# A change to a kernel

A Trainium2 kernel in raw Bass. Each change is traced through the code before it is run; then its result is given, and at the end why.

## The inputs

The reference program's inputs, by name, type and shape:

~~~text
L0_attn_a_x: float32 [8, 512, 128]
L0_attn_a_Wq: float32 [128, 128]
L0_attn_a_Wk: float32 [128, 128]
L0_attn_a_Wv: float32 [128, 128]
L0_attn_a_Wo: float32 [128, 128]
L0_attn_b_W_attn: float32 [384, 128]
L0_attn_b_W_out: float32 [128, 128]
L0_ffn_Ws: float32 [128, 8]
L0_ffn_bs: float32 [8]
L0_ffn_Wg: float32 [8, 128, 344]
L0_ffn_Wu: float32 [8, 128, 344]
L0_ffn_Wd: float32 [8, 344, 128]
L1_attn_a_Wk: float32 [128, 1024]
L1_attn_a_Wv: float32 [128, 1024]
L1_attn_a_Wq: float32 [128, 1024]
L1_attn_a_Wbeta: float32 [128, 16]
L1_attn_a_Wout: float32 [1024, 128]
L1_attn_b_Wq: float32 [128, 128]
L1_attn_b_Wk: float32 [128, 128]
L1_attn_b_Wv: float32 [128, 128]
L1_attn_b_Wp: float32 [128, 128]
L1_attn_b_bp: float32 [128]
L1_attn_b_rel_embed: float32 [256, 128]
L1_ffn_gate_w: float32 [8, 128]
L1_ffn_down_w: float32 [8, 64, 128]
L1_ffn_down_b: float32 [8, 64]
L1_ffn_up_w: float32 [8, 128, 64]
L1_ffn_up_b: float32 [8, 128]
~~~

## The kernel

This version passes the check below. Parts that the changes do not touch are left out, as marked.

~~~python
from contextlib import ExitStack
import concourse.bass as bass
from concourse import mybir
F32 = mybir.dt.float32
BF16 = mybir.dt.bfloat16
ACT = mybir.ActivationFunctionType
ALU = mybir.AluOpType
AX = mybir.AxisListType
P = 128
T = 512
NT = T // P
H = 16
HD = P // H
DM = 64
NC2 = H * DM // P
E = 8
EPS = 1e-5
MASKED = -1e30
Q_PART = [0, 1, 2, 0, 1, 0]
K_PART = [0, 0, 0, 1, 1, 2]
SLOTS = len(Q_PART)
KROWS = SLOTS * HD
G4 = 4
NG = H // G4
BLOCKS = [(0, 0), (0, 1), (0, 2), (0, 3), (1, 1), (1, 2), (1, 3), (3, 3), (2, 2), (2, 3)]
SLOT = {b: n for n, b in enumerate(BLOCKS)}
COLS = len(BLOCKS) * P
JOBS = [[0], [1, 3], [2]]
JOB_AT = [0, 512, 1024]
JOB_N = [512, 512, 256]
C_JOBS = [[0], [1], [2, 3]]
C_AT = [0, 512, 896]
C_N = [512, 384, 384]
C_COL = [0, 512, 896, 1152]
ROWS4 = 3 * G4
JOBS4 = ROWS4 * NG
LEAD = 16
BELOW = HD + 1
LAYERS = ["attn_a", "moe_1", "attn_b", "moe_2", "lin_attn", "adapter_1", "rel_attn", "adapter_2"]
def build(nc, a_x, a_wq, a_wk, a_wv, a_wo, b_wattn, b_wout, m_ws, m_bs, m_wg, m_wu, m_wd,
          l_wk, l_wv, l_wq, l_wbeta, l_wout, r_wq, r_wk, r_wv, r_wp, r_bp, r_rel,
          d_gate, d_dw, d_db, d_uw, d_ub, out):
    B = a_x.shape[0]
    F = m_wg.shape[2]
    FT = [(j * P, min(P, F - j * P)) for j in range((F + P - 1) // P)]
    NF = len(FT)
    BN = d_dw.shape[1]
    KD = E * BN // P
    assert (a_x.shape[1], a_x.shape[2]) == (T, P) and r_rel.shape[0] == 2 * P and 2 * BN == P
    with ExitStack() as ctx:
        def sb(name, shape, dt=F32):
            return ctx.enter_context(nc.sbuf_tensor(name, shape, dt))
        def sem(name):
            return ctx.enter_context(nc.semaphore(name))
# ... lines 55 to 63 left out
        before = sb("before", [P, E, E])
# ... lines 65 to 99 left out
        WORK = 29736
        work = sb("work", [P, WORK])
        def part(at, shape, dt=F32):
# ... lines 103 to 115 left out
        NSTAGE = 3 + 1 + 4 + 2 + KD + KD
        stage, at = part(0, [NSTAGE, P])
        stage_qk, at = part(at, [2, P])
        stage_gate, at = part(at, [P])
        rel_res, at = part(at, [2 * P])
        q_st, at = part(0, [H // 2, T], BF16)
        k_st, at = part(at, [H // 2, T], BF16)
        ring_at = at
        res, at = part(ring_at, [2, T])
        k_parts, at = part(at, [3, T], BF16)
        q_parts, at = part(ring_at + 3072, [3, T + 2], BF16)
        qk_part = lambda w, n: (q_parts[:, n, 1:T + 1], k_parts[:, n, :])[w]
        q4, at4 = part(0, [NG, T])
        k4, at4 = part(at4, [NG, T])
        prob4, at4 = part(at4, [2, G4, COLS])
        summed, at4 = part(at4, [2, T])
        max_tile, at4 = part(at4, [2, NT, G4 * 32])
        rden4, at4 = part(at4, [2, NT, G4])
        IC = 16
        q_masked0, _ = part(ring_at, [2, IC, NT * H], BF16)
        q_masked1, at = part(ring_at + 2 * T + 3 * T // 2, [2, IC, NT * H], BF16)
# ... lines 137 to 140 left out
        sc, at = part(at2, [H, len(BLOCKS), P])
        r_neg_max, at = part(at, [2, NT])
        r_rden, at = part(at, [2, NT, G4])
        silu, at = part(0, [2, T])
        hidden, at = part(at, [2, NF, T])
        lg, at = part(at, [NT, E])
        gt, at = part(at, [NT, E, E])
        eq, at = part(at, [NT, E, E])
        rank, at = part(at, [NT, E])
        top, at = part(at, [NT])
        lgd, at = part(at, [NT, E])
        ex, at = part(at, [NT, E])
        mix, at = part(at, [NT, E])
        tot, at = part(at, [NT])
        l_qT, at = part(0, [NC2, T])
        l_kT, at = part(at, [NC2, T])
        l_k, at = part(at, [NT, H * DM])
        l_v, at = part(at, [NT, H * DM])
        l_vk, at = part(at, [NT, H * DM])
        l_sq, at = part(at, [2, T])
        l_sqk, at = part(at, [2, 512])
        l_wt, at = part(at, [2, 2, NT, P])
        l_st, at = part(at, [2, NT - 1, P])
        l_tmp, at = part(at, [2, NT, P])
        l_beta, at = part(at, [NT, H])
        l_ssum, at = part(at, [2, NT, H])
        l_rec, at = part(at, [2, NT, H])
        l_inv, at = part(at, [2, NT, H])
        pooled, at = part(0, [1])
        pool_rep, at = part(at, [P])
        d_hid, at = part(at, [KD, T])
        d_up, at = part(at, [KD, P])
        d_lg, at = part(at, [E])
        d_negm, at = part(at, [1])
        d_ex, at = part(at, [E])
        d_z, at = part(at, [1])
        d_gt, at = part(at, [E, E])
        d_eq, at = part(at, [E, E])
        d_rank, at = part(at, [E])
        d_w, at = part(at, [E])
        d_s, at = part(at, [1])
        d_w4, at = part(at, [KD])
        d_wT, at = part(at, [P])
        psum = ctx.enter_context(nc.psum_tensor("banks", [P, 8, 512], F32))
        def bank(n):
            return psum[:, n, :]
# ... lines 187 to 205 left out
        p_qk = sem("attn_padded_products")
        p_st = sem("attn_padded_columns")
        p_v = sem("attn_value_products")
        s_zero = sem("attn_max_zeroed")
# ... lines 210 to 307 left out
        CONSTS = 5 + 2 * SLOTS + 1 + G4 + 4
        ROW_JOBS = [(3, 2, 0), (2, 3, 0), (0, 3, 3 * P), (1, 4, 0)]
# ... lines 310 to 332 left out
        def _(sp):
# ... lines 334 to 342 left out
            def turn(b, last):
                if not last:
                    sp.wait_ge(x_done, 2)
                    sp.dma_start(x_next[:, :, :], x_rows[b + 1]).then_inc(x_in, 16)
                sp.wait_ge(x_done, 16)
                sp.dma_start(out_rows[b], x[:, :, :]).then_inc(x_out, 16)
                sp.wait_ge(ended, 4)
                sp.sem_clear(turn_sems)
                sp.nop().then_inc(started, 1)
                sp.wait_ge(x_out, 16 * b + 16)
                if not last:
                    sp.nop().then_inc(x_free, 1)
            with sp.Fori(0, B - 1) as b:
                turn(b, False)
            turn(B - 1, True)
        def column_head(c):
            return (c + 2) % G4
        def pad_bank(i):
            return 3 + i % 4
        def pool_norm(eng, n):
            for t, done in ((0, 8), (2, 12)):
                eng.wait_ge(normed, 12 * n + done)
                eng.tensor_tensor(rstd[:, t:t + 2], rstd[:, t:t + 2], half[:, 0:1].to_broadcast([P, 2]),
                                  ALU.pow).then_inc(rstd_ok, 1)
        def pool_attn(eng, n):
            for c in range(JOBS4):
                G, hh, j = c // ROWS4, column_head(c), c % ROWS4 // G4
                eng.wait_ge(s_exp, JOBS4 * n + c + 1)
                v = prob4[:, G % 2, hh, C_COL[j]:C_COL[j] + P]
                if j == 2:
                    v = bass.AP(v.tensor, v.offset, [list(v.ap[0]), [C_COL[3] - C_COL[2], 2], [1, P]])
                eng.affine_select(out=v, in_=v, compare_op=ALU.is_ge, fill=0.0, base=0,
                                  pattern=[[0, 2], [1, P]] if j == 2 else [[1, P]],
                                  channel_multiplier=-1).then_inc(s_keep, 1)
        def mask_q(eng, c, n):
            src = q_parts[:, n, 0:T].rearrange("p (t i) -> p i t", t=NT)[:, IC * c:IC * c + IC, :]
            return eng.tensor_tensor(q_masked[c % 2][:, n, :, :].rearrange("p i (t h) -> p i t h", t=NT),
                                     src.unsqueeze(3).to_broadcast([P, IC, NT, H]),
                                     head_of[:, :].unsqueeze(1).unsqueeze(1).to_broadcast([P, IC, NT, H]),
                                     ALU.mult)
        def pool_rel(eng):
            def mask(c):
                if c % 2 == 0:
                    return
                if c == 1:
                    eng.wait_ge(r_shift, 1)
                    eng.wait_ge(a_lo, 2)
                else:
                    eng.wait_ge(r_rel_ok, 2 * (IC // 8) * (c - 1))
                mask_q(eng, c, 1).then_inc(r_qmp, 1)
# ... lines 393 to 489 left out
        def spread_job(w, at):
            return 4 * (at // 2) + 2 * w + at % 2
        def wait_stacked(eng, w, at):
            if w == 0:
                eng.wait_ge(a_qst, at + 1)
            elif at < 2:
                eng.wait_ge(a_kst, at + 1)
            else:
                eng.wait_ge(a_ksa, at - 1)
        def spread_bank(i):
            return 4 + i % 4
        def act_norm(eng, n):
            half_T = T // 2
            for i in range(2):
                eng.wait_ge(xn_T, 2 * n + i + 1)
                cols = slice(half_T * i, half_T * i + half_T)
                m = eng.activation(xnT[:, cols], bank(6 + i)[:, cols], ACT.Copy)
            m.then_inc(xnT_ok, 1)
        def act_parts(eng, scale):
            eng.wait_ge(a_proj, 1)
            eng.activation(qk_part(0, 0), bank(0), ACT.Copy, scale=scale).then_inc(a_hi, 1)
            eng.wait_ge(a_proj, 2)
            eng.activation(qk_part(1, 0), bank(1), ACT.Copy).then_inc(a_hi, 1)
            for w in range(2):
                eng.wait_ge(a_res, w + 1)
                eng.activation(qk_part(w, 1), res[:, w, :], ACT.Copy).then_inc(a_mid, 1)
        def act_stack(eng, w, at):
            i = spread_job(w, at)
            eng.wait_ge(a_spread, i + 1)
            eng.activation((q_st, k_st)[w][:, at, :], bank(spread_bank(i)),
                           ACT.Copy).then_inc((a_qst, a_ksa)[w], 1)
        def group_columns(eng, n, G, bk):
            if n == 2:
                eng.wait_ge(a_pv, G4 * (G + 1))
            else:
                eng.wait_ge(s_pv, NG * n + G + 1)
            if G >= 1:
                eng.wait_ge(a_rows, NG * n + G)
            eng.activation(xnT[:, :], bank(bk), ACT.Copy).then_inc(a_cols, 1)
        def act_attn(eng, n, scale):
            for i in range(2 * NG):
# ... lines 531 to 533 left out
                else:
                    m = eng.activation(k4[:, i // 2, :], bank(pad_bank(i)), ACT.Identity, bias=k_one[:, 0:1])
                m.then_inc(p_st, 1)
            for c in range(JOBS4):
                G, hh, j = c // ROWS4, column_head(c), c % ROWS4 // G4
                if G >= 2 and c % ROWS4 == 0:
                    eng.wait_ge(s_pv, NG * n + G - 1)
                eng.wait_ge(s_col, JOBS4 * n + c + 1)
                eng.activation(prob4[:, G % 2, hh, C_AT[j]:C_AT[j] + C_N[j]], bank(3 + c % 3)[:, 0:C_N[j]],
                               ACT.Exp).then_inc(s_exp, 1)
                if G >= 1 and c % ROWS4 == 6:
                    group_columns(eng, n, G - 1, 6 + (G - 1) % 2)
            group_columns(eng, n, NG - 1, 6 + (NG - 1) % 2)
            eng.wait_ge(a_oT, n + 1)
            eng.activation(xnT[:, :], bank(0), ACT.Copy).then_inc(a_oTs, 1)
        def act_moe(eng, n):
            eng.wait_ge(m_lgd, n + 1)
            eng.activation(ex[:, :, :], lgd[:, :, :], ACT.Exp).then_inc(m_ex, 1)
            for i in range(E * NF):
                w = FT[i % NF][1]
                eng.wait_ge(m_g, E * NF * n + i + 1)
                if i >= 2:
                    eng.wait_ge(m_h, E * NF * n + i - 1)
                eng.activation(silu[0:w, i % 2, :], bank(i % 2)[0:w, :], ACT.Silu).then_inc(m_silu, 1)
        def act_lin(eng):
# ... lines 559 to 561 left out
            def value_rows(i):
                eng.wait_ge(l_vp, i + 1)
                half, t = i // NT, i % NT
                eng.activation(l_v[:, t, 512 * half:512 * half + 512], bank(2 + i % 2), ACT.Copy).then_inc(l_vr, 1)
# ... lines 566 to 580 left out
            def columns(c):
                eng.wait_ge(l_oT, c + 1)
                eng.activation(l_kT[:, c, :], bank(6 + c % 2), ACT.Copy).then_inc(l_oTs, 1)
            for c in range(NC2):
# ... lines 585 to 589 left out
                for r in range(2):
                    own = slice(DM * r, DM * r + DM)
                    i = eng.activation(l_st[own, c % 2, :, own],
                                       bank(2 + c % 2)[own, 0:(NT - 1) * P].rearrange("p (u d) -> p u d", d=P)[:, :, own],
                                       ACT.Copy)
                i.then_inc(l_sts, 1)
# ... lines 596 to 598 left out
            columns(NC2 - 1)
        def act_adapter(eng, n):
            eng.wait_ge(d_lgs, n + 1)
            eng.activation(d_ex[:, :], d_lg[:, :], ACT.Exp, bias=d_negm[:, 0:1],
                           accum_out=d_z[:, 0:1]).then_inc(d_exs, 1)
            for k in range(KD):
                eng.wait_ge(d_dn, KD * n + k + 1)
                eng.activation(d_hid[:, k, :], bank(k), ACT.Gelu, bias=down_b[:, k:k + 1]).then_inc(d_hs, 1)
            eng.wait_ge(d_wTp, n + 1)
            eng.activation(d_wT[0:E, :], bank(6)[0:E, 0:P], ACT.Copy).then_inc(d_wTs, 1)
        def act_rel(eng):
            act_parts(eng, float(HD) ** -0.5)
            act_stack(eng, 0, 0)
            act_stack(eng, 0, 1)
            for i in range(P // 8):
                q8 = slice(8 * i, 8 * i + 8)
                eng.wait_ge(r_rel_ok, 2 * i + 2)
                v = bank((2 * i + 1) % 4).rearrange("p (i t h) -> p h t i", i=8, t=NT)
                eng.activation(sc[:, :, 1:10:4, q8], v[:, :, 1:4, :], ACT.Copy)
                eng.activation(sc[:, :, 3, q8], v[:, :, 3, :], ACT.Copy).then_inc(r_odd, 1)
                eng.wait_ge(r_even, i + 1)
                v = bank((2 * i) % 4).rearrange("p (i t h) -> p h t i", i=8, t=NT)
                eng.activation(sc[:, :, 2:7:4, q8], v[:, :, 2:4, :], ACT.Copy).then_inc(r_late, 1)
                if i % 4 == 2 and i // 2 + 1 < H // 2:
                    act_stack(eng, 0, i // 2 + 1)
                    act_stack(eng, 0, i // 2 + 2)
                if i % 4 == 0 and i > 0:
                    act_stack(eng, 1, i // 2)
                    act_stack(eng, 1, i // 2 + 1)
            def exps(h):
                at = {0: 0, 1: P, 2: 3 * P, 3: 6 * P}
                if h >= 2:
                    eng.wait_ge(r_pT, 3 * (h - 1))
                for n, (t, bk, col) in enumerate(ROW_JOBS):
                    eng.wait_ge(r_max, 4 * h + (3 if n == 1 else n + 1))
                    eng.activation(r_prob[:, h % 2, at[t]:at[t] + (t + 1) * P],
                                   bank(bk)[:, col:col + (t + 1) * P], ACT.Exp,
                                   bias=r_neg_max[:, h % 2, t:t + 1]).then_inc(r_p, 1)
            def columns(h):
                for j in range(2):
                    eng.wait_ge(r_pT, 3 * h + j + 1)
                    if h >= 2:
                        eng.wait_ge(a_pv, h - 1)
                    eng.activation(r_probT[:, h % 2, JOB_AT[j]:JOB_AT[j] + JOB_N[j]],
                                   bank(5 + (3 * h + j) % 2)[:, 0:JOB_N[j]], ACT.Copy).then_inc(r_pTa, 1)
            for i in range(1, H + 3):
                if i - 3 >= G4 and (i - 3) % G4 == 0:
                    group_columns(eng, 2, (i - 3) // G4 - 1, 7)
                if 2 <= i <= H + 1:
                    columns(i - 2)
                if i <= H:
                    exps(i - 1)
            group_columns(eng, 2, NG - 1, 7)
            eng.wait_ge(a_oT, 3)
            eng.activation(xnT[:, :], bank(0), ACT.Copy).then_inc(a_oTs, 1)
        @block.scalar
        def _(eng):
            eng.wait_ge(weights, 6)
            with eng.Fori(0, B) as b:
                act_norm(eng, 0)
                act_attn(eng, 0, float(HD) ** -0.5)
                act_norm(eng, 1)
                act_moe(eng, 0)
                act_norm(eng, 2)
                act_attn(eng, 1, float(P) ** -0.5)
                act_norm(eng, 3)
                act_moe(eng, 1)
                act_norm(eng, 4)
                act_lin(eng)
                act_norm(eng, 5)
                act_adapter(eng, 0)
                act_norm(eng, 6)
                act_rel(eng)
                act_norm(eng, 7)
                act_adapter(eng, 1)
                eng.nop().then_inc(ended, 1)
                eng.wait_ge(started, b + 1)
        def pe_norm(eng, n):
            for t in range(NT):
                eng.wait_ge(xn_ok, 4 * n + t + 1)
                m = eng.transpose(bank(6 + t // 2)[:, P * t:P * t + P], xn[:, t, :], ident[:, :])
                if t % 2 == 1:
                    m.then_inc(xn_T, 1)
        def pe_project(eng, w):
            eng.wait_ge(xnT_ok, 7)
            eng.matmul(bank(0), w[:, 0, :], xnT[:, :], start=True, stop=True).then_inc(a_proj, 1)
            eng.matmul(bank(1), w[:, 1, :], xnT[:, :], start=True, stop=True).then_inc(a_proj, 1)
            for t in range(NT):
                m = eng.matmul(bank(2)[:, P * t:P * t + P], xnT[:, P * t:P * t + P], w[:, 2, :],
                               start=True, stop=True)
            m.then_inc(a_proj, 1)
        def pe_spread(eng, step):
            w2 = step % 2
            places = [2 * (step // 2), 2 * (step // 2) + 1]
            if step >= 2:
                wait_stacked(eng, w2, places[1] - 2)
            for x_part in range(3):
                if step < 2:
                    eng.wait_ge((a_hi, a_mid, a_lo)[x_part], w2 + 1)
                for at in places:
                    spread = (spread_q, spread_k)[w2][:, x_part, at].rearrange("p r s d -> p (r s d)")
                    m = eng.matmul(bank(spread_bank(spread_job(w2, at))), spread,
                                   qk_part(w2, x_part), start=(x_part == 0), stop=(x_part == 2))
                    if x_part == 2:
                        m.then_inc(a_spread, 1)
        def weigh_columns(eng, bk, h, p_cols):
            row = 32 * (h % G4)
            for s in range(NT):
                at = P * SLOT[(s, s)]
                m = eng.matmul(bank(bk)[row:row + HD + 1, P * s:T], values[:, s, h, :],
                               p_cols[:, h % 2, at:at + T - P * s], start=(s == 0), stop=(s == NT - 1))
            m.then_inc(a_pv, 1)
        def group_rows(eng, n, G, bk):
            eng.wait_ge(a_cols, NG * n + G + 1)
            for t in range(NT):
                m = eng.transpose(bank(bk)[:, P * t:P * t + P], xnT[:, P * t:P * t + P], ident[:, :])
            m.then_inc(a_rows, 1)
        def pe_out(eng, n, w_out, bias):
            eng.wait_ge(a_o, NG * (n + 1))
            for t in range(NT):
                m = eng.transpose(bank(0)[:, P * t:P * t + P], xn[:, t, :], ident[:, :])
            m.then_inc(a_oT, 1)
            out = [bank(1 + t // 2)[:, P * (t % 2):P * (t % 2) + P] for t in range(NT)]
            if bias is not None:
                for t in range(NT):
                    eng.matmul(out[t], ones_row, bias, start=(t % 2 == 0), stop=False, skip_group_check=True)
            eng.wait_ge(a_oTs, n + 1)
            for t in range(NT):
                m = eng.matmul(out[t], xnT[:, P * t:P * t + P], w_out, start=bias is None, stop=True,
                               skip_group_check=True)
                if t % 2 == 1:
                    m.then_inc(a_y, 1)
        def stacked(st, h, cols):
            r = h % 2
            return st[64 * r:64 * r + KROWS, h // 2, cols]
        def row_tiles(k):
            return ([3], [2], [1, 0])[k % ROWS4 // G4], k % G4
        def pe_attn(eng, n, w):
            def project(i):
                if i >= 4:
                    eng.wait_ge(p_st, 2 * NG * n + i - 3)
                for hh in range(G4):
                    h = G4 * (i // 2) + hh
                    w_h = padded_k[n][:, h, :] if i % 2 else spaced_q[n][:, BELOW * h:BELOW * h + 32]
                    m = eng.matmul(bank(pad_bank(i))[32 * hh:32 * hh + 32, :], w_h, xnT[:, :],
                                   start=True, stop=True)
                m.then_inc(p_qk, 1)
            def score_rows(k):
                G = k // ROWS4
                tiles, hh = row_tiles(k)
                if k % ROWS4 == 0:
                    eng.wait_ge(p_st, 2 * NG * n + 2 * G + 2)
                if k >= 3:
                    eng.wait_ge(s_max, JOBS4 * n + k - 2)
                own = slice(32 * hh, 32 * hh + 32)
                col = 0
                for t in tiles:
                    N = (t + 1) * P
                    m = eng.matmul(bank(k % 3)[:, col:col + N], q4[own, G, P * t:P * t + P], k4[own, G, 0:N],
                                   start=True, stop=True)
                    col += N
                m.then_inc(s_row, 1)
            def max_columns(G):
                eng.wait_ge(s_max, JOBS4 * n + ROWS4 * (G + 1))
                if G == 0:
                    eng.wait_ge(p_st, 2 * NG * (n + 1))
                if G >= 2:
                    eng.wait_ge(a_o, NG * n + G - 1)
                for t in range(NT):
                    m = eng.transpose(bank(6 + G % 2)[:, P * t:P * t + P],
                                      max_tile[:, G % 2, t, :], ident[:, :])
                m.then_inc(s_maxT, 1)
            def score_columns(c):
                G, hh = c // ROWS4, column_head(c)
                if c % ROWS4 == 0:
                    eng.wait_ge(s_shift, NG * n + G + 1)
                if c >= 3:
                    eng.wait_ge(s_exp, JOBS4 * n + c - 2)
                else:
                    eng.wait_ge(p_st, 2 * NG * (n + 1))
                own = slice(32 * hh, 32 * hh + 32)
                col = 0
                for s in C_JOBS[c % ROWS4 // G4]:
                    N = T - P * s
                    m = eng.matmul(bank(3 + c % 3)[:, col:col + N], k4[own, G, P * s:P * s + P],
                                   q4[own, G, P * s:T], start=True, stop=True)
                    col += N
                m.then_inc(s_col, 1)
            def weigh_group(G, keys):
                last = min(keys[-1], 2)
                eng.wait_ge(s_keep, JOBS4 * n + ROWS4 * G + G4 * (last + 1))
                eng.wait_ge(a_v, n + 1)
                for s in keys:
                    for hh in range(G4):
                        m = eng.matmul(bank(6 + G % 2)[32 * hh:32 * hh + 32, P * s:T],
                                       val_row[:, s, BELOW * (G4 * G + hh):BELOW * (G4 * G + hh) + 32],
                                       prob4[:, G % 2, hh, C_COL[s]:C_COL[s] + T - P * s],
                                       start=(s == 0), stop=(s == NT - 1))
                if keys[-1] == NT - 1:
                    m.then_inc(s_pv, 1)
            eng.wait_ge(xnT_ok, 2 * n + 1)
            project(0)
            project(1)
            for t in range(NT):
                m = eng.matmul(bank(7)[:, P * t:P * t + P], xnT[:, P * t:P * t + P], w[:, 0, :],
                               start=True, stop=True)
            m.then_inc(p_v, 1)
            for k in range(3):
                score_rows(k)
            for i in range(2, 2 * NG):
                project(i)
                score_rows(i + 1)
            for k in range(2 * NG + 1, JOBS4 + LEAD):
                if k < JOBS4:
                    score_rows(k)
                if k >= LEAD:
                    c = k - LEAD
                    G, at = c // ROWS4, c % ROWS4
                    score_columns(c)
                    if at == 7:
                        weigh_group(G, [0])
                    if at == 11:
                        weigh_group(G, [1])
                    if G >= 1 and at == 3:
                        weigh_group(G - 1, [2, 3])
                    if G >= 1 and at == 9:
                        group_rows(eng, n, G - 1, 6 + (G - 1) % 2)
                if k % ROWS4 == 2 and ROWS4 <= k < JOBS4 + 3:
                    max_columns(k // ROWS4 - 1)
            weigh_group(NG - 1, [2, 3])
            group_rows(eng, n, NG - 1, 6 + (NG - 1) % 2)
            pe_out(eng, n, w[:, 1, :], None)
        def pe_moe(eng, n):
            eng.wait_ge(experts_in, 16 * len(expert_loads))
            eng.wait_ge(xnT_ok, 2 * n + 2)
            for t in range(NT):
                m = eng.matmul(bank(6)[:, E * t:E * t + E], xnT[:, P * t:P * t + P], ws[:, :], start=True, stop=True)
            m.then_inc(m_logit, 1)
            def down(e):
                eng.wait_ge(m_h, NF * (E * n + e + 1))
                if e >= 2:
                    eng.wait_ge(m_acc, E * n + e - 1)
                for t in range(NT):
                    for j, (_, w) in enumerate(FT):
                        m = eng.matmul(bank(4 + e % 2)[:, P * t:P * t + P],
                                       hidden[0:w, e % 2, j, P * t:P * t + P], wd[0:w, e, j, :],
                                       start=(j == 0), stop=(j == NF - 1))
                m.then_inc(m_y, 1)
            for e in range(E):
                for j, (f0, w) in enumerate(FT):
                    i = NF * e + j
                    if i >= 2:
                        eng.wait_ge(m_silu, E * NF * n + i - 1)
                    eng.matmul(bank(i % 2)[0:w, :], wg[:, e, f0:f0 + w], xnT[:, :],
                               start=True, stop=True).then_inc(m_g, 1)
                    if i >= 2:
                        eng.wait_ge(m_h, E * NF * n + i - 1)
                    eng.matmul(bank(2 + i % 2)[0:w, :], wu[:, e, f0:f0 + w], xnT[:, :],
                               start=True, stop=True).then_inc(m_u, 1)
                if e >= 1:
                    down(e - 1)
            down(E - 1)
        def pe_lin(eng):
            eng.wait_ge(lin_in, 16 * len(lin_loads))
            eng.wait_ge(xnT_ok, 5)
            for t in range(NT):
                m = eng.matmul(bank(6)[:, H * t:H * t + H], xnT[:, P * t:P * t + P], wbeta[:, :],
                               start=True, stop=True)
            m.then_inc(l_bz, 1)
            def sum_squares(i):
                eng.wait_ge(l_sqr, i + 1)
                for t in range(NT):
                    at = H * t + 2 * i
                    m = eng.matmul(bank(5)[:, at:at + 2], l_sq[:, i % 2, P * t:P * t + P], pair_of[:, :],
                                   start=True, stop=True)
                m.then_inc(l_ss, 1)
            def key_rows(i):
                if i >= 2:
                    eng.wait_ge(l_kr, i - 1)
                half, t = i // NT, i % NT
                eng.wait_ge(l_qk, 2 * NT * (half + 1))
                for u in range(NT):
                    m = eng.transpose(bank(2 + i % 2)[:, P * u:P * u + P],
                                      l_kT[:, NT * half + u, P * t:P * t + P], ident[:, :])
                m.then_inc(l_pn, 1)
            for i in range(2 * NC2):
                if i >= 2:
                    eng.wait_ge(l_qk, i - 1)
                eng.matmul(bank(i % 2), (wq_l, wk_l)[i % 2][:, P * (i // 2):P * (i // 2) + P], xnT[:, :],
                           start=True, stop=True).then_inc(l_pq, 1)
                if i >= NC2 and i % 2 == 1:
                    key_rows((i - NC2) // 2)
                if i % 2 == 1:
                    sum_squares(i // 2)
            for i in range(NT, 2 * NT):
                key_rows(i)
            eng.wait_ge(l_kr, NC2)
            for i in range(NC2):
                if i >= 2:
                    eng.wait_ge(l_vr, i - 1)
                eng.matmul(bank(2 + i % 2), xnT[:, P * (i % NT):P * (i % NT) + P],
                           wv_l[:, 512 * (i // NT):512 * (i // NT) + 512],
                           start=True, stop=True).then_inc(l_vp, 1)
            def scores(c):
                if c >= 1:
                    eng.wait_ge(l_wts, 2 * c)
                else:
                    eng.wait_ge(l_qk, 2 * NC2)
                for t in range(NT):
                    for r in range(2):
                        m = eng.matmul(bank(r)[:, P * t:P * t + P], l_kT[64 * r:64 * r + 64, c, P * t:P * t + P],
                                       l_qT[64 * r:64 * r + 64, c, P * t:P * t + P], start=True, stop=True)
                        if t == NT - 1:
                            m.then_inc(l_sc, 1)
            def states(c):
                eng.wait_ge(l_vks, c + 1)
                if c >= 2:
                    eng.wait_ge(l_sts, c - 1)
                else:
                    eng.wait_ge(l_vr, NC2)
                for u in range(NT - 1):
                    m = eng.matmul(bank(2 + c % 2)[:, P * u:P * u + P], l_k[:, u + 1, P * c:P * c + P],
                                   l_vk[:, u + 1, P * c:P * c + P], start=True, stop=True)
                m.then_inc(l_stp, 1)
            def outputs(c):
                eng.wait_ge(l_wts, 2 * c + 2)
                eng.wait_ge(l_sums, c + 1)
                if c >= 2:
                    eng.wait_ge(l_ts, c - 1)
                else:
                    eng.wait_ge(l_ssc, 1)
                for t in range(NT):
                    o = bank(4 + c % 2)[:, P * t:P * t + P]
                    for r in range(2):
                        m = eng.matmul(o[:, DM * r:DM * r + DM], l_wt[:, c % 2, r, t, :],
                                       l_vk[:, t, P * c + DM * r:P * c + DM * r + DM],
                                       start=(r == 0), stop=(t == NT - 1 and r == 1), skip_group_check=True)
                    if t < NT - 1:
                        m = eng.matmul(o, l_qT[:, c, P * t:P * t + P], l_st[:, c % 2, t, :],
                                       start=False, stop=True, skip_group_check=True)
                m.then_inc(l_o, 1)
            def transposes(c):
                eng.wait_ge(l_os, c + 1)
                if c >= 2:
                    eng.wait_ge(l_oTs, c - 1)
                for t in range(NT):
                    m = eng.transpose(bank(6 + c % 2)[:, P * t:P * t + P], l_v[:, t, P * c:P * c + P], ident[:, :])
                m.then_inc(l_oT, 1)
            for c in range(NC2 + 3):
                if c < NC2:
                    scores(c)
                    states(c)
                if 1 <= c <= NC2:
                    outputs(c - 1)
                if c >= 3:
                    transposes(c - 3)
            eng.wait_ge(l_oTs, NC2)
            for t in range(NT):
                for c in range(NC2):
                    m = eng.matmul(bank(t // 2)[:, P * (t % 2):P * (t % 2) + P], l_kT[:, c, P * t:P * t + P],
                                   wout_l[:, c, :], start=(c == 0), stop=(c == NC2 - 1))
                if t % 2 == 1:
                    m.then_inc(l_y, 1)
        def pe_adapter(eng, n):
            eng.wait_ge(xnT_ok, (6, 8)[n])
            for k in range(KD):
                eng.matmul(bank(k), downT[:, k, :], xnT[:, :], start=True, stop=True).then_inc(d_dn, 1)
                if k == 0:
                    eng.wait_ge(d_pool, n + 1)
                    eng.matmul(bank(6)[:, 0:E], pool_rep[:, :], gateT[:, :], start=True,
                               stop=True).then_inc(d_gate_ok, 1)
            eng.wait_ge(d_ws, n + 1)
            eng.transpose(bank(6)[0:E, 0:P], d_w[:, :], ident[:, :]).then_inc(d_wTp, 1)
            eng.wait_ge(d_hs, KD * (n + 1))
            eng.wait_ge(d_ups, n + 1)
            for t in range(NT):
                o = bank(4 + t // 2)[:, P * (t % 2):P * (t % 2) + P]
                for k in range(KD):
                    m = eng.matmul(o, d_hid[:, k, P * t:P * t + P], d_up[:, k, :], start=(k == 0), stop=(k == KD - 1))
                if t % 2 == 1:
                    m.then_inc(d_y, 1)
                if t == 0:
                    eng.wait_ge(d_wTs, n + 1)
                    eng.matmul(bank(7)[:, 0:P], d_wT[0:E, :], up_b[:, :], start=True, stop=True).then_inc(d_bias, 1)
        def pe_rel(eng, w):
            pe_project(eng, w)
            eng.wait_ge(a_res, 2)
            eng.wait_ge(a_v, 3)
            pe_spread(eng, 0)
            pe_spread(eng, 1)
            for i in range(P // 8):
                for par in range(2):
                    k = 2 * i + par
                    if i >= 2:
                        eng.wait_ge((r_even, r_odd)[par], i - 1)
                    if i >= 2 and par == 0:
                        eng.wait_ge(r_late, i - 1)
                    c = 8 * i // IC
                    eng.wait_ge(r_qm, c + 1 + c // 2 + 1)
                    if c >= 1:
                        eng.wait_ge(r_qmp, (c + 1) // 2)
                    for q in range(8 * i, 8 * i + 8):
                        first = (P * par - q) % (2 * P)
                        for n, (rp, qp) in enumerate([(0, 0), (0, 1), (1, 0)]):
                            m = eng.matmul(bank(k % 4)[:, 64 * (q % 8):64 * (q % 8) + 64],
                                           relT[:, rp, first:first + P], q_masked[c % 2][:, qp, q % IC, :],
                                           start=(n == 0), stop=(n == 2))
                    m.then_inc(r_rel_ok, 1)
                if i % 2 == 1 and i // 2 + 2 < H // 2:
                    pe_spread(eng, i // 2 + 2)
            def qk(h, j):
                k = 3 * h + j
                if k >= 2:
                    eng.wait_ge(r_sum, k - 1)
                else:
                    eng.wait_ge(r_even, P // 8)
                    eng.wait_ge(r_late, P // 8)
                    eng.wait_ge(r_odd, P // 8)
                    wait_stacked(eng, 0, H // 2 - 1)
                    wait_stacked(eng, 1, H // 2 - 1)
                col = 0
                for s in JOBS[j]:
                    N = T - P * s
                    eng.matmul(bank(k % 2)[:, col:col + N], stacked(k_st, h, slice(P * s, P * s + P)),
                               stacked(q_st, h, slice(P * s, T)), start=True, stop=False)
                    m = eng.matmul(bank(k % 2)[:, col:col + P], identb[:, :], mask_kq[:, :],
                                   start=False, stop=True)
                    col += N
                m.then_inc(r_main, 1)
            def rows(h):
                eng.wait_ge(r_sum, 3 * (h + 1))
                for i, (t, bk, col) in enumerate(ROW_JOBS):
                    if h >= 1 and i != 2:
                        eng.wait_ge(r_p, 4 * (h - 1) + (1, 3, 3, 4)[i])
                    for s in range(t + 1):
                        m = eng.transpose(bank(bk)[:, col + P * s:col + P * s + P], sc[:, h, SLOT[(s, t)], :],
                                          ident[:, :])
                    if i != 1:
                        m.then_inc(r_sT, 1)
            def columns(h, j):
                at = {0: 0, 1: P, 2: 3 * P, 3: 6 * P}
                k = 3 * h + j
                if j == 0:
                    eng.wait_ge(r_p, 4 * (h + 1))
                    if h >= G4 + 2 and h % G4 == 2:
                        eng.wait_ge(a_o, 2 * NG + h // G4)
                if k >= 2:
# ... lines 1046 to 1056 left out
            def weigh(h):
                G, hh = h // G4, h % G4
                eng.wait_ge(r_pTa, 2 * h + 2)
                eng.wait_ge(r_pTv, h + 1)
                if hh == 0 and G >= 1:
                    eng.wait_ge(a_cols, 2 * NG + G)
                weigh_columns(eng, 7, h, r_probT)
            for i in range(H + 3):
# ... lines 1065 to 1074 left out
                if 2 <= i <= H + 1:
                    columns(i - 2, 2)
                if i - 3 >= G4 and (i - 3) % G4 == 0:
                    eng.wait_ge(r_pTa, 2 * (i - 2) + 2)
                    group_rows(eng, 2, (i - 3) // G4 - 1, 5 + (3 * (i - 2) + 1) % 2)
# ... lines 1080 to 1113 left out
        def _(eng):
            steps = [0]
            def link(ins):
                steps[0] += 1
                ins.then_inc(step, 1)
                eng.wait_ge(step, steps[0])
            def flat(n):
                return bank(n).rearrange("p (t d) -> p t d", t=NT)
            def norm(n, rest_of_x=None):
# ... lines 1123 to 1125 left out
                for seen, what, t in ((0, "stats", 0), (0, "stats", 1), (1, "mean", 0), (0, "stats", 2),
                                      (3, "var", 0), (2, "mean", 1), (0, "stats", 3), (6, "var", 1),
                                      (4, "mean", 2), (7, "mean", 3), (9, "var", 2), (10, "var", 3)):
                    if (what, t) == ("stats", 2) and n > 0:
                        if rest_of_x:
                            rest_of_x()
# ... lines 1132 to 1141 left out
                for t in range(NT):
                    eng.wait_ge(rstd_ok, 2 * n + t // 2 + 1)
                    eng.tensor_scalar(xn[:, t, :], src[:, t, :], moments[:, t, 0:1], rstd[:, t:t + 1],
                                      ALU.subtract, ALU.mult).then_inc(xn_ok, 1)
            def add_to_x(bk, done, n, src=x):
                def half(i):
                    eng.wait_ge(done, 2 * n + i + 1)
                    tiles = slice(2 * i, 2 * i + 2)
                    eng.tensor_tensor(x[:, tiles, :], src[:, tiles, :],
                                      bank(bk + i)[:, 0:2 * P].rearrange("p (t d) -> p t d", t=2),
                                      ALU.add).then_inc(x_done, 1)
                half(0)
                return lambda: half(1)
            def copy_values(bk):
                eng.tensor_copy(values[:, :, :, 0:HD], bank(bk).rearrange("p (t h d) -> p t h d", t=NT, h=H))\
                   .then_inc(a_v, 1)
            def parts_of_qk(scale):
# ... lines 1159 to 1171 left out
            def stack_k(at):
                i = spread_job(1, at)
                eng.wait_ge(a_spread, i + 1)
                eng.tensor_copy(k_st[:, at, :], bank(spread_bank(i))).then_inc(a_kst, 1)
            def heads_out(n, G, bk, inv):
                eng.wait_ge(a_rows, NG * n + G + 1)
                o = bank(bk).rearrange("p (t h d) -> p t h d", t=NT, h=G4)
                link(eng.reciprocal(inv[:, G % 2, :, :].unsqueeze(3), o[:, :, :, HD:HD + 1]))
                eng.tensor_tensor(
                    xn[:, :, HD * G4 * G:HD * G4 * (G + 1)].rearrange("p t (h d) -> p t h d", h=G4),
                    o[:, :, :, 0:HD], inv[:, G % 2, :, :].unsqueeze(3).to_broadcast([P, NT, G4, HD]),
                    ALU.mult).then_inc(a_o, 1)
            def attn(n):
# ... lines 1185 to 1187 left out
                def row_max(k):
                    G = k // ROWS4
                    tiles, hh = row_tiles(k)
                    eng.wait_ge(s_row, JOBS4 * n + k + 1)
                    if G >= 2:
                        eng.wait_ge(s_maxT, NG * n + G - 1)
                    if k >= 2:
                        eng.wait_ge(s_max, JOBS4 * n + k - 1)
                    col = 0
                    for t in tiles:
                        N = (t + 1) * P
# ... lines 1199 to 1204 left out
                def shift_q(G):
                    eng.wait_ge(s_maxT, NG * n + G + 1)
                    eng.tensor_tensor(q4[:, G, :], q4[:, G, :], bank(6 + G % 2), ALU.subtract)\
                       .then_inc(s_shift, 1)
                for k in range(JOBS4 + 3):
                    if k < JOBS4:
                        row_max(k)
                    for G in range(2):
                        if k == ROWS4 * (G + 1) + LEAD + 9:
                            heads_out(n, G, 6 + G, rden4)
                    if k % ROWS4 == 2 and k >= ROWS4:
                        shift_q(k // ROWS4 - 1)
                for G in range(2, NG):
# ... lines 1218 to 1273 left out
                def reduce_keys(j):
                    half, t = j // NT, j % NT
                    eng.wait_ge(l_sqks, j + 1)
                    eng.tensor_reduce(l_ssum[:, 1, t, 8 * half:8 * half + 8],
                                      l_sqk[:, j % 2, :].rearrange("p (h d) -> p h d", d=DM), AX.X,
                                      ALU.add).then_inc(l_ssk, 1)
# ... lines 1280 to 1300 left out
                def scale_values(c):
                    eng.wait_ge(l_vr, NT * (c // NT + 1))
                    src = l_v[:, :, P * c:P * c + P].rearrange("p t (r d) -> p t r d", r=2)
                    dst = l_vk[:, :, P * c:P * c + P].rearrange("p t (r d) -> p t r d", r=2)
                    eng.tensor_tensor(dst, src,
                                      l_inv[:, 1, :, 2 * c:2 * c + 2].unsqueeze(3).to_broadcast([P, NT, 2, DM]),
                                      ALU.mult).then_inc(l_vks, 1)
                def mask_scores(c):
                    for r in range(2):
                        h = 2 * c + r
                        eng.wait_ge(l_sc, h + 1)
                        if c >= 2:
                            eng.wait_ge(l_o, c - 1)
                        eng.tensor_tensor(l_wt[:, c % 2, r, :, :], flat(r),
                                          keep_ge[:, :].unsqueeze(1).to_broadcast([P, NT, P]),
                                          ALU.mult).then_inc(l_wts, 1)
                def sum_states(c):
                    eng.wait_ge(l_sts, c + 1)
                    s = [l_st[:, c % 2, u, :] for u in range(NT - 1)]
                    link(eng.tensor_tensor(s[1], s[1], s[2], ALU.add))
                    eng.tensor_tensor(s[0], s[0], s[1], ALU.add).then_inc(l_sums, 1)
                def scale_out(c):
                    eng.wait_ge(l_o, c + 1)
                    if c >= 2:
                        eng.wait_ge(l_os, c - 1)
                    o = bank(4 + c % 2).rearrange("p (t r d) -> p t r d", t=NT, r=2)
                    dst = l_tmp[:, c % 2, :, :].rearrange("p t (r d) -> p t r d", r=2)
                    eng.tensor_tensor(dst, o,
                                      l_inv[:, 0, :, 2 * c:2 * c + 2].unsqueeze(3).to_broadcast([P, NT, 2, DM]),
                                      ALU.mult).then_inc(l_ts, 1)
# ... lines 1331 to 1341 left out
            def adapter(n):
# ... lines 1343 to 1347 left out
                link(eng.tensor_copy(d_lg[:, :], bank(6)[:, 0:E]))
                eng.tensor_reduce(d_negm[:, 0:1], d_lg[:, :], AX.X, ALU.max, negate=True).then_inc(d_lgs, 1)
                mine = d_lg[:, :].unsqueeze(2).to_broadcast([P, E, E])
                other = d_lg[:, :].unsqueeze(1).to_broadcast([P, E, E])
# ... lines 1352 to 1376 left out
            def rel():
                parts_of_qk(float(HD) ** -0.5)
                def mask(c):
                    if c == 0:
                        eng.wait_ge(r_shift, 1)
                        eng.wait_ge(a_lo, 2)
                    if c >= 2:
                        eng.wait_ge(r_rel_ok, 2 * (IC // 8) * (c - 1))
                    mask_q(eng, c, 0).then_inc(r_qm, 1)
                    if c % 2 == 0:
                        mask_q(eng, c, 1).then_inc(r_qm, 1)
# ... lines 1388 to 1391 left out
                for i in range(P // 8):
                    eng.wait_ge(r_rel_ok, 2 * i + 1)
                    v = bank((2 * i) % 4).rearrange("p (i t h) -> p h t i", i=8, t=NT)
                    q8 = slice(8 * i, 8 * i + 8)
                    eng.tensor_copy(sc[:, :, 0:9:4, q8], v[:, :, 0:3, :])
                    eng.tensor_copy(sc[:, :, 7, q8], v[:, :, 3, :]).then_inc(r_even, 1)
# ... lines 1398 to 1404 left out
                def add(h, j):
                    k = 3 * h + j
                    eng.wait_ge(r_main, k + 1)
                    b = JOB_AT[j] // P
                    v = sc[:, h, b:b + JOB_N[j] // P, :].rearrange("p b i -> p (b i)")
                    eng.tensor_tensor(v, v, bank(k % 2)[:, 0:JOB_N[j]], ALU.add).then_inc(r_sum, 1)
                def row_max(h):
                    for i, (t, bk, col) in enumerate(ROW_JOBS):
                        eng.wait_ge(r_sT, 3 * h + (1, 2, 2, 3)[i])
                        eng.tensor_reduce(r_neg_max[:, h % 2, t:t + 1], bank(bk)[:, col:col + (t + 1) * P], AX.X,
                                          ALU.max, negate=True).then_inc(r_max, 1)
                def column(h):
                    eng.wait_ge(r_pT, 3 * h + 3)
                    if h >= 2:
                        eng.wait_ge(a_pv, h - 1)
                    eng.tensor_copy(r_probT[:, h % 2, JOB_AT[2]:JOB_AT[2] + JOB_N[2]],
                                    bank(5 + (3 * h + 2) % 2)[:, 0:JOB_N[2]]).then_inc(r_pTv, 1)
                for i in range(H + 2):
# ... lines 1423 to 1429 left out
                    if i >= 2:
                        column(i - 2)
                    if i - 3 >= G4 and (i - 3) % G4 == 0:
                        heads_out(2, (i - 3) // G4 - 1, 5 + (3 * (i - 2) + 1) % 2, r_rden)
                heads_out(2, NG - 1, 7, r_rden)
# ... lines 1435 to 1487 left out
_INS = ['L0_attn_a_x', 'L0_attn_a_Wq', 'L0_attn_a_Wk', 'L0_attn_a_Wv', 'L0_attn_a_Wo', 'L0_attn_b_W_attn',
# ... lines 1489 to 1492 left out
def kernel(**inputs):
# ... lines 1494 to 1499 left out
    for name in _INS:
        a = _np.ascontiguousarray(inputs[name])
        arrays[f"in_{name}_dram"] = a
        args.append(nc.dram_tensor(f"in_{name}_dram", a.shape, _mybir.dt.from_np(a.dtype), kind="ExternalInput").ap())
    shape = arrays["in_L0_attn_a_x_dram"].shape
    args.append(nc.dram_tensor("out_0_dram", shape, _mybir.dt.float32, kind="ExternalOutput").ap())
# ... lines 1506 to 1509 left out
~~~

## The check

Each version is built for the chip and then run in the instruction-level simulator with its race detector on. The run must end, and the outputs must be finite and agree with the reference within bounds. A version can fail by a data race, a semaphore race, a deadlock, NaN or inf, wrong values, a read of memory that it has not written, or a refusal by the build. The simulator fills memory that was never written with NaN and refuses most reads of bytes that still belong to an earlier tile.

## Change 1, to the kernel above

~~~diff
--- before.py
+++ after.py
@@ -796,6 +796,9 @@
                                        start=(s == 0), stop=(s == NT - 1))
                 if keys[-1] == NT - 1:
                     m.then_inc(s_pv, 1)
+            def fill_strip(idle, bk):
+                own = slice(32 * idle, 32 * idle + 32)
+                eng.matmul(bank(bk)[:, 0:2 * P], k4[own, 0, 0:P], k4[own, 0, 0:2 * P], start=True, stop=True)
             eng.wait_ge(xnT_ok, 2 * n + 1)
             project(0)
             project(1)
@@ -811,10 +814,17 @@
             for k in range(2 * NG + 1, JOBS4 + LEAD):
                 if k < JOBS4:
                     score_rows(k)
+                if 2 * NG + 2 <= k < LEAD - 2:
+                    idle = (k + 2) % G4
+                    eng.wait_ge(p_st, 2 * NG * n + 5 + idle)
+                    fill_strip(idle, 3 + idle)
                 if k >= LEAD:
                     c = k - LEAD
                     G, at = c // ROWS4, c % ROWS4
                     score_columns(c)
+                    idle = (column_head(c) + 2) % G4
+                    if k >= JOBS4 + 4 and idle < 3:
+                        fill_strip(idle, idle)
                     if at == 7:
                         weigh_group(G, [0])
                     if at == 11:
~~~

### Trace

1. Hunk one adds `fill_strip(idle, bk)` on the PE queue. It is a matmul with stationary `k4[own, 0, 0:P]` and moving `k4[own, 0, 0:2 * P]` on 32 rows, writing 128 partitions × 256 columns of `bank(bk)`. Hunk two adds two callers. The first runs for k = 10..13 with idle = 0,1,2,3, a wait on `p_st` for 8n+5+idle, and banks 3,4,5,6. The second runs for k = 52..63 (c = 36..47) after `score_columns(c)`, with idle = (column_head+2)%4 = c%4. For idle < 3 it writes bank idle, with no wait. No semaphore is incremented.

2. Operand legality. Operands are fp32 in SBUF, 32 rows starting at 0, 32, 64 or 96, as `score_rows` takes them. Output is 256 fp32 columns in one bank (1 KiB). Both operands start on the same partition. `start=True, stop=True` leaves no group open.

3. Is `k4[:, 0, :]` written before k = 10? `act_attn` writes k4 for i = 1 on all partitions (`bank(pad_bank(i))`, bias `k_one`) and then increments `p_st`; a wait for 5 covers its count of 2. Lines 531-533 are left out, but each trip of that loop ends in `m.then_inc(p_st, 1)`. DVE's `shift_q` rewrites q4 only, which the filler does not read.

4. Are banks 3..6 free at k = 10..13? `pad_bank(i)` puts projects 4,5,6,7 in banks 3,4,5,6, and their evacuations bring `p_st` to 5,6,7,8. The filler into bank 3+idle waits for exactly 5+idle, so ACT has finished reading that bank. Project 7 was issued before k = 9, so no later project reuses the bank. For n = 1 the waits are 13..16 of a total of 16.

5. Could those waits hang? ACT runs its eight evacuations before any Exp, and they need products that PE already issued. PE at k = 10 therefore waits on nothing that depends on itself. Nor does the count pass 8(n+1).

6. Next users of banks 3..6. `max_columns(0)` at k = 14 transposes into bank 6 using all 128 rows; the filler there used strip 3. `score_columns(0)` at k = 16 writes bank 3 from strip 2, where the filler used strip 0; c = 1 pairs strip 3 with strip 1, c = 2 strip 0 with strip 2. The Trainium skill's PSUM page warns that different row tiles must not write one bank at once. Does anything separate them? The full-row transposes lie between, and c = 0 also waits for `s_shift`, which DVE raises after `s_maxT`. The TensorE page states that MATMULs start and complete in program order, so `s_maxT` implies the fillers are finished.

7. Neighbours at once in flight: k = 10..13 `score_rows` uses banks 1,2,0,1 and strips 2,3,0,1; fillers use banks 3,4,5,6 and strips 0,1,2,3. No bank is shared. Bank 7, with the value products, is untouched.

8. Late fillers lack a wait: can DVE still be reading banks 0..2? The last `score_rows`, k = 45,46,47, fill banks 0,1,2. `max_columns(3)` is issued at k = 50 (50%12 = 2 and 50 < 51), and waits `s_max` ≥ 48(n+1). The increments in `row_max` are left out, but the printed wait uses one per job. Hence every row maximum is done two trips before k = 52.

9. Late row tiles: c = 36 gives bank 0 strip 0, c = 37 bank 1 strip 1, c = 38 bank 2 strip 2, c = 39 none, c = 40 bank 0 strip 0 again. Bank and strip always match, so fillers into one bank share a row tile. `score_columns` beside them uses banks 3..5; in these trips ACT reads those and banks 6/7, not 0..2.

10. After the last fillers (c = 44,45,46), `weigh_group(3, [2, 3])` and `group_rows` use full rows, and `pe_out` waits for `a_o` before transposing into bank 0. Its matmuls into banks 1 and 2 use `start=True`, so filler data and bits are overwritten. Bank 6 is likewise overwritten: transposes, then `start=(s == 0)`.

11. Later reuse of k4's bytes by `hidden` follows `m_g` and `m_u`, raised by later PE matmuls that complete after the fillers. The write-after-read is ordered.

12. Forecast: no fault appears. The riskiest access is the unguarded late write to banks 0..2; `eng.wait_ge(s_max, JOBS4 * n + ROWS4 * (G + 1))` at k = 50 closes it. The filler results are discarded, so the outputs should stay as before.

Verdict before the run: it passes the check (chance of passing: 91 in 100).

### Result

The version passed the check. It also gave the right result on a Trainium2 chip.

## Why change 1 passed

A near version failed with a data race:

~~~text
PsumBankConflict: PSUM bank conflict (core 0): PE WRITE(banks) and the earlier PE WRITE(banks) both use PSUM bank 3, partitions 0-31, and nothing orders them: the earlier instruction is PE instruction #72 and engine PE is only synchronized with PE instructions through #63. PSUM collision: two Tensor Engine matmuls from different row tiles (stationary operands at SBUF partitions 96 and 0, tiling mode 32x128) write the same PSUM bank quadrant (partitions 0-127 and 0-127) without ordering. The PE array runs different row tiles of one tiling mode concurrently; on trn2 this is NRT error 1004 (PSUM_COLLISION) at 4 or more fp32 columns per matmul and silently wrong sums at 1-2 columns.
[cut]
~~~

From that version to this one:

~~~diff
--- before.py
+++ after.py
@@ -797,7 +797,6 @@
                 if keys[-1] == NT - 1:
                     m.then_inc(s_pv, 1)
-            def fill_strip(k, bk):
-                idle = 32 * ((k + 2) % G4)
-                own = slice(idle, idle + 32)
+            def fill_strip(idle, bk):
+                own = slice(32 * idle, 32 * idle + 32)
                 eng.matmul(bank(bk)[:, 0:2 * P], k4[own, 0, 0:P], k4[own, 0, 0:2 * P], start=True, stop=True)
             eng.wait_ge(xnT_ok, 2 * n + 1)
@@ -816,13 +815,15 @@
                 if k < JOBS4:
                     score_rows(k)
-                if k < LEAD - 2:
-                    eng.wait_ge(p_st, 2 * NG * n + 5)
-                    fill_strip(k, 3)
+                if 2 * NG + 2 <= k < LEAD - 2:
+                    idle = (k + 2) % G4
+                    eng.wait_ge(p_st, 2 * NG * n + 5 + idle)
+                    fill_strip(idle, 3 + idle)
                 if k >= LEAD:
                     c = k - LEAD
                     G, at = c // ROWS4, c % ROWS4
                     score_columns(c)
-                    if k >= JOBS4 + 4:
-                        fill_strip(c + 2, 0)
+                    idle = (column_head(c) + 2) % G4
+                    if k >= JOBS4 + 4 and idle < 3:
+                        fill_strip(idle, idle)
                     if at == 7:
                         weigh_group(G, [0])
~~~

The weak place is which row strip writes which PSUM bank. A filler's stationary operand is `k4[own, 0, 0:P]`, so its strip is its row tile, and it writes all four quadrants of its bank. The rule comes from the message and the skill's PSUM page: different row tiles of one tiling mode may not write one bank quadrant unordered.

In this version `fill_strip(idle, 3 + idle)` gives each early filler its own bank (strips 0 to 3, banks 3 to 6), and `fill_strip(idle, idle)` with `idle < 3` gives banks 0, 1 and 2 one strip each. The wait `2 * NG * n + 5 + idle` makes ACT's evacuation of that bank finish first.

The near version sent every early filler to bank 3 through `fill_strip(k, 3)`, with the strip rotating by `(k + 2) % G4`. The message names bank 3 and stationary operands at partitions 96 and 0. That fits two such fillers in succession, strip 3 (k = 9) then strip 0 (k = 10); the pair is likely, since the text gives no source line. Its late `fill_strip(c + 2, 0)` rotates strips in bank 0 as well, which its run does not show.

The trace in hindsight. The forecast was right. Steps 6, 8 and 9 decided it: the fillers' bank and strip match, the `s_max` wait at k = 50 orders the last `score_rows` ahead of the late fillers in banks 0 to 2, and before the score columns `max_columns(0)` with `s_shift` separates fillers from the next users of banks 3 to 5.

Step 9's "c = 36 gives bank 0 strip 0" and "Bank and strip always match" stand on a recount: idle = (c + 4) % 4 = c % 4. Step 6's strips 2, 3, 0 against 0, 1, 2 also stand. 

Step 8 leaned on the left-out increments of `row_max`, and step 3 on left-out lines of `act_attn`. The pass settles both doubts for the simulator, and the chip run gave the right result.

To carry over. When filler matmuls on 32-row strips are added, list for each PSUM bank quadrant the row tiles of one tiling mode that write it, and find the wait or explicit drain that orders any two that differ.
